# A change to a kernel

A Trainium2 kernel in raw Bass. Each change is traced through the code before it is run; then its result is given, and at the end why.

## The inputs

From the reference program:

~~~python
kernel_name = 'mk_xattn_ffn_d4_seqx_r4_7f59fb'
~~~

The reference program's inputs, by name, type and shape:

~~~text
x: float32 [4, 512, 512]
ctx_1024: float32 [4, 512, 256]
fside_BxSx2_0: float32 [4, 512, 2]
L0_xattn_in_proj_w: float32 [512, 256]
L0_xattn_conv_w: float32 [512, 4]
L0_xattn_conv_b: float32 [512]
L0_xattn_x_proj_w: float32 [48, 512]
L0_xattn_dt_proj_w: float32 [512, 16]
L0_xattn_dt_proj_b: float32 [512]
L0_xattn_A_log: float32 [512, 16]
L0_xattn_D: float32 [512]
L0_ffn_gate_W_packed: int32 [4096, 256]
L0_ffn_gate_scales: float32 [4096, 16]
L0_ffn_up_W_packed: int32 [4096, 256]
L0_ffn_up_scales: float32 [4096, 16]
L0_ffn_down_W_packed: int32 [512, 2048]
L0_ffn_down_scales: float32 [512, 128]
L1_xattn_Wq: float32 [512, 512]
L1_xattn_Wkv: float32 [256, 1024]
L1_xattn_Wout: float32 [512, 512]
L1_xattn_bout: float32 [512]
L1_ffn_w_gate: float32 [2048, 512]
L1_ffn_w_up: float32 [2048, 512]
L1_ffn_w_down: float32 [512, 2048]
L2_xattn_Wq: float32 [128, 256]
L2_xattn_bq: float32 [128]
L2_xattn_Wk: float32 [128, 256]
L2_xattn_bk: float32 [128]
L2_ffn_w1: float32 [2048, 512]
L2_ffn_g1: float32 [512]
L2_ffn_w2: float32 [2048, 512]
L2_ffn_g2: float32 [512]
L2_ffn_w3: float32 [512, 2048]
L2_ffn_g3: float32 [2048]
L3_xattn_in_proj_w: float32 [512, 256]
L3_xattn_conv_w: float32 [512, 1, 4]
L3_xattn_conv_b: float32 [512]
L3_xattn_x_proj_w: float32 [48, 512]
L3_xattn_dt_proj_w: float32 [512, 16]
L3_xattn_dt_proj_b: float32 [512]
L3_xattn_A_log: float32 [512, 16]
L3_xattn_D: float32 [512]
L3_ffn_W_gate: float32 [16, 512]
L3_ffn_W_qkv: float32 [1536, 512]
~~~

## The kernel

This version passes the check below. Parts that the changes do not touch are left out, as marked.

~~~python
from contextlib import ExitStack
import numpy as np
import concourse.bass as bass
from concourse import mybir
F32 = mybir.dt.float32
BF16 = mybir.dt.bfloat16
F16 = mybir.dt.float16
F32R = mybir.dt.float32r
I32 = mybir.dt.int32
ALU = mybir.AluOpType
ACT = mybir.ActivationFunctionType
AX = mybir.AxisListType
P = 128
B, L, D = 4, 512, 512
C = 256
NT = B * L // P
TB = L // P
KD = D // P
KC = C // P
BANK = 512
MAGIC = 1.5 * 2.0 ** 23
class Chain:
    def __init__(self, eng, sem):
        self.eng, self.sem, self.n, self.base = eng, sem, 0, 0
    def did(self, ins):
        ins.then_inc(self.sem, 1)
        self.n += 1
        return self.base + self.n
    def settle(self):
        self.eng.wait_ge(self.sem, self.base + self.n)
    def step(self, ins):
        self.did(ins)
        self.settle()
class Chip:
    def __init__(self, nc, ctx):
        self.nc, self.ctx, self.count = nc, ctx, 0
        self.X = self.sb("X", [P, NT, D])
        self.XN = self.sb("XN", [P, NT, D])
        self.ctxT = self.sb("ctxT", [P, KC, B * L])
        self.ident = self.sb("ident", [P, P])
        self.identb = self.sb("identb", [P, P], BF16)
        self.absmean = self.sb("absmean", [P, 6])
        self.loaded, self.stored = nc.alloc_semaphore("x_loaded"), nc.alloc_semaphore("output_stored")
        self.stores = 0
    def sb(self, name, shape, dt=F32, ctx=None):
        return (ctx or self.ctx).enter_context(self.nc.sbuf_tensor(name, shape, dt))
    def ps(self, name, shape, dt=F32, ctx=None):
        return (ctx or self.ctx).enter_context(self.nc.psum_tensor(name, shape, dt))
    def sem(self, name):
        return self.nc.alloc_semaphore(name)
    def run(self, stage, *args, **kw):
        with self.nc.cleanup_on_exit():
            stage(self, *args, **kw)
        self.nc.all_engine_barrier()
class ScanWeights:
    def __init__(self, chip, name, st, in_w, conv_w, conv_b, x_w, dt_w, dt_b, a_log, d_skip, rows=None, spare=None):
        self.EB, self.R, self.N, self.TAPS = in_w.shape[0] // P, dt_w.shape[1], a_log.shape[1], conv_w.shape[1]
        self.W = self.R + 2 * self.N
        self.in_w, self.x_w, self.dt_w, self.a_log = in_w, x_w, dt_w, a_log
        self.conv_w, self.vectors = conv_w, (conv_b, dt_b, d_skip)
        def sb(n, shape):
            return chip.sb(f"{name}_{n}", shape, F32, st)
        if rows:
# ... lines 64 to 70 stand in the diff
        self.a_in = sb("a_in", [P, self.EB, self.N])
        self.small = sb("small", [P, self.EB, self.TAPS + 3])
        self.s_rows, self.s_small = chip.sem(name + "_rows_loaded"), chip.sem(name + "_small_loaded")
    ROWS, SMALL = 48, 80
    def load_rows(self, sp):
        sp.dma_start(self.in_rows[:], self.in_w.rearrange("(e p) c -> p e c", p=P)).then_inc(self.s_rows, 16)
        sp.dma_start(self.x_rows[:], self.x_w).then_inc(self.s_rows, 16)
        sp.dma_start(self.dt_rows[:], self.dt_w.rearrange("(e p) c -> p e c", p=P)).then_inc(self.s_rows, 16)
    def load_small(self, sp):
        small, taps = self.small, self.TAPS
        sp.dma_start(self.a_in[:], self.a_log.rearrange("(e p) c -> p e c", p=P)).then_inc(self.s_small, 16)
        sp.dma_start(small[:, :, 0:taps], self.conv_w.rearrange("(e p) c -> p e c", p=P)).then_inc(self.s_small, 16)
        for i, v in enumerate(self.vectors):
# ... lines 84 to 97 stand in the diff
                     ).then_inc(self.s_half, 16)
def stage_start(chip, x, ctx_dram, weights, pos, freq, table):
    nc = chip.nc
    X, ctxT, ident = chip.X, chip.ctxT, chip.ident
    with ExitStack() as st:
        cn = chip.sb("ctx_rows", [P, NT, C], F32, st)
        pt = chip.ps("ctx_pt", [P, 2, 4, P], F32, st)
        A = pos.shape[2]
# ... lines 106 to 117 left out
        s_c = chip.sem("start_ctx")
        s_one, s_id, s_idb = chip.sem("start_zero"), chip.sem("start_ident"), chip.sem("start_identb")
# ... lines 120 to 122 left out
        def _(sp):
# ... lines 124 to 128 left out
            sp.dma_start(cn[:], ctx_dram.rearrange("b (t p) c -> p (b t) c", p=P)).then_inc(s_c, 16)
# ... lines 130 to 136 left out
        def _(pool):
            pool.memset(ident[:], 0.0).then_inc(s_one, 1)
            pool.wait_ge(s_one, 1)
# ... lines 140 to 142 left out
        def _(pe):
# ... lines 144 to 150 left out
            pe.wait_ge(s_c, 16)
# ... lines 152 to 193 left out
class Norm:
    def __init__(self, chip, name, st, eps=1e-5):
        self.chip, self.X, self.XN, self.eps = chip, chip.X, chip.XN, eps
        self.statistics = chip.sb(name + "_stats", [P, NT, 6], F32, st)
        self.mv = chip.sb(name + "_mv", [P, NT, 2], F32, st)
        self.std, self.rstd, self.shift = (chip.sb(f"{name}_{n}", [P, NT], F32, st) for n in ("std", "rstd", "shift"))
        self.epst = chip.sb(name + "_eps", [P, 1], F32, st)
        self.s_st, self.s_mv, self.s_eps, self.s_std, self.s_rs, self.s_sh, self.s_xa, self.s_xd = (
            chip.sem(f"{name}_{n}") for n in (
                "stats", "mv", "eps", "std", "rstd", "shift", "xn_act", "xn_dve"))
# ... lines 204 to 217 left out
    def root(self, act):
        act.wait_ge(self.s_eps, 1)
        act.wait_ge(self.s_mv, NT)
        act.activation(self.std[:], self.mv[:, :, 1], ACT.Sqrt, bias=self.epst[:]).then_inc(self.s_std, 1)
# ... lines 222 to 228 left out
    def even_rows(self, dve):
        for t in range(0, NT, 2):
            dve.tensor_scalar(self.XN[:, t, :], self.X[:, t, :], self.mv[:, t, 0:1], self.rstd[:, t:t + 1],
                              ALU.subtract, ALU.mult).then_inc(self.s_xd, 1)
    def odd_rows(self, act):
        act.wait_ge(self.s_sh, 1)
        for t in range(1, NT, 2):
            act.activation(self.XN[:, t, :], self.X[:, t, :], ACT.Identity, bias=self.shift[:, t:t + 1],
                           scale=self.rstd[:, t:t + 1]).then_inc(self.s_xa, 1)
# ... lines 238 to 252 left out
def stage_mamba(chip, name, bc_dram, weights, then=None, given=None):
    nc, X, XN, ctxT, ident = chip.nc, chip.X, chip.XN, chip.ctxT, chip.ident
    EB, R, N, TAPS, W = weights.EB, weights.R, weights.N, weights.TAPS, weights.W
    EH = EB // 2
    FIRST, NB = 1 if given else 0, B + 1 if then else B
    NU = 2 * N
    with ExitStack() as st:
        def sb(n, shape, dt=F32):
            return chip.sb(f"{name}_{n}", shape, dt, st)
# ... lines 262 to 268 stand in the diff
            return (nxt if b == B else weights).small
        skip, taps = sb("skip", [P, EB, P]), sb("taps", [P, EB, TAPS, P])
        xin = sb("xin", [P, EB, TAPS - 1 + L])
        xdbl, positive = sb("xdbl", [W, L]), XN[:, 3 * TB:4 * TB, :]
        u = [sb(f"u{i}", [P, EB, L]) for i in range(2)]
        delta, du = ([[at if given else sb(n + "0", [P, EH, L]), sb(n + "0_second", [P, EH, L])]] for n, at in (
            ("delta", given and given.delta), ("du", given and given.du)))
        for x, n in ((delta, "delta"), (du, "du")):
            x.append([sb(f"{n}1_{h}", [P, EH, L]) for h in range(2)])
        def tiles(x, b, e, count):
            return x[b % 2][e // EH][:, e % EH:e % EH + count, :]
        def tile(x, b, e):
            return x[b % 2][e // EH][:, e % EH, :]
        NH, NA, ND = 4, 3, 4
        dB = [sb(f"dB{i}", [P, EH, L])[:] for i in range(2)]
        dB += [XN[:, 2 * TB + 2 * i:2 * TB + 2 * i + 2, :] for i in range(2)]
        H = sb("H", [P, 2 * NH, L])
        HD, HP = ([H[:, i * NH + r, :] for r in range(NH)] for i in range(2))
        NS = 5
        BC = [sb(f"BC{i}", [P, 2, L]) for i in range(NS)]
        in_rows, x_rows, dt_rows = weights.in_rows, weights.x_rows, weights.dt_rows
# ... lines 290 to 296 stand in the diff
            return sum(own(i) for i in range(n))
        def gate(b):
            return XN[:, b % 2 * TB:(b % 2 + 1) * TB, :]
        s_wt, s_wc = sem("w_transposed"), sem("w_copied")
        s_wg, s_wgc, s_diag, s_park = sem("reweigh"), sem("reweigh_copied"), sem("diagonals"), sem("parked")
        s_given, s_gu = sem("given_second"), sem("given_u")
        s_a, s_skip, s_pad = sem("a"), sem("skip"), sem("padded")
        s_x, s_xin, s_conv, s_u = sem("x_proj_in"), sem("xin"), sem("conv"), sem("u")
# ... lines 305 to 311 stand in the diff
        s_ad, s_ap = sem("added_first"), sem("added_second")
        s_z, s_y0, s_yt, s_add = sem("gate"), sem("y_start"), sem("y_transposed"), sem("added")
        s_yz = [sem("gated_first"), sem("gated_second")]
# ... lines 315 to 323 stand in the diff
        def project_at(b):
            return (3, 4, 5, 6) if b < FIRST else PROJECT
        ITEMS = []
        if not given:
# ... lines 328 to 355 left out
        def _(sp):
            def park(i, h):
                rows = slice(h * EH, (h + 1) * EH)
                here = tiles((delta, du)[i - 1], B, h * EH, EH) if i else u[0][:, rows, :]
                sp.dma_start(parked[i][:, rows, :], here).then_inc(s_park, 16)
            def rows_of(b, k):
                n, src = b * NU + k, bc_parked if b < FIRST else bc_dram[b]
# ... lines 363 to 365 left out
                    sp.wait_ge(s_ho, owned(n - NS + 1))
                sp.dma_start(BC[n % NS][:], src.rearrange("(w n) t -> n w t", w=2)[k % N:k % N + 1].broadcast_to(
                    [P, 2, L])).then_inc(s_bc[n % NS], 16)
            if given:
# ... lines 370 to 376 stand in the diff
                    sp.dma_start(out[0][1][:], parked[i][:, EH:EB, :]).then_inc(s_given, 16)
                sp.dma_start(u[0][:, EH:EB, :], parked[0][:, EH:EB, :]).then_inc(s_gu, 16)
            for b in range(NB):
                if b >= FIRST:
                    sp.wait_ge(s_dblc, b + 1)
                    sp.dma_start(bc_parked if b == B else bc_dram[b], xdbl[R:W, :]).then_inc(s_bcd, 16)
                    sp.wait_ge(s_bcd, 16 * (b + 1 - FIRST))
                if b == B:
                    sp.wait_ge(s_du, NB * EB)
                    sp.wait_ge(s_del, NB * EB)
# ... lines 387 to 397 left out
        def first_weights(pe):
            pe.wait_ge(weights.s_rows, weights.ROWS)
# ... lines 400 to 407 left out
            pe.wait_ge(s_skip, EB)
            pe.wait_ge(s_diag, EB * TAPS)
            pe.wait_ge(s_pad, 2)
        @block.tensor
        def _(pe):
            if given:
                for sem_, count in ((s_x, EB), (s_conv, EB), (s_dbl, 1), (s_dt, EB), (s_sum, EB)):
                    pe.sem_inc(sem_, count)
            else:
                first_weights(pe)
            def free_bank(n):
# ... lines 419 to 423 left out
                elif kind == "project":
                    pe.wait_ge(s_xin, b * EB + i + 1)
                elif kind == "conv":
                    pe.wait_ge(s_u, b * EB + i + 1)
                elif kind == "xdbl":
                    pe.wait_ge(s_dblc, b + 1)
                elif kind == "step":
                    pe.wait_ge(s_relu, b * EB + i + 1)
                elif kind == "sum":
                    pe.wait_ge(s_del, b * EB + i + 1)
                    pe.wait_ge(s_du, b * EB + i + 1)
                else:
                    pe.wait_ge(s_add, b * TB + i + 1)
            def work(kind, b, i):
                out = bank(kind, b, i)
                free_bank(PLACE[kind, b, i])
                if kind == "reweigh":
                    pe.wait_ge(nxt.s_rows, nxt.ROWS)
# ... lines 442 to 457 left out
                elif kind == "conv":
                    pe.wait_ge(s_xin, b * EB + i + 1)
                    if given:
                        pe.wait_ge(s_pad, 2)
                        pe.wait_ge(s_diag, EB * TAPS)
                    elif b == B:
                        pe.wait_ge(s_diag, 2 * EB * TAPS)
                    for k in range(TAPS):
                        m = pe.matmul(out, taps[:, i, k, :], xin[:, i, k:k + L], start=(k == 0), stop=(k == TAPS - 1))
                    m.then_inc(s_conv, 1)
                elif kind == "xdbl":
                    pe.wait_ge(s_u, (b + 1) * EB)
                    for e in range(EB):
                        m = pe.matmul(out[0:W], x_T[:, e, :], u[b % 2][:, e, :], start=(e == 0), stop=(e == EB - 1))
                    m.then_inc(s_dbl, 1)
                elif kind == "step":
                    pe.wait_ge(s_dblc, b + 1)
# ... lines 475 to 484 stand in the diff
                        pe.wait_ge(s_yz[j], 2 * (b + 1))
                    for e in range(EB):
                        m = pe.transpose(out[:, e * P:(e + 1) * P], gate(b)[:, e, i * P:(i + 1) * P], ident[:])
                    m.then_inc(s_yt, 1)
            def y_start(b, h, j):
                if 2 * b + h:
                    pe.wait_ge(s_yz[j], 2 * b + h)
                elif given:
                    pe.wait_ge(s_skip, EB)
                if b < FIRST:
# ... lines 495 to 510 left out
            for b in range(B):
                for k in range(NU):
# ... lines 513 to 518 left out
                    if n >= 2 and k % N != 2:
                        add_pool(n - 2)
                    if k % N == GATED[0]:
                        y_start(b, k // N, 0)
                        add_dve(n - 1)
                    if k % N:
                        add_dve(n)
            for n in range(B * NU - 2, B * NU):
                add_pool(n)
            for item in ITEMS[-TB:]:
# ... lines 529 to 541 stand in the diff
                act.copy(in_T[:], ps_w[:, 0:KC, :]).then_inc(s_wc, 1)
                act.copy(x_T[:], ps_y[:, 0, 0:EB * W].rearrange("p (e w) -> p e w", e=EB)).then_inc(s_wc, 1)
                act.copy(dt_T[:], ps_y[0:R, 1, :]).then_inc(s_wc, 1)
            act.wait_ge(s_pad, 2)
            def reweigh(b, i):
# ... lines 547 to 550 left out
                elif i == KC:
                    act.copy(x_T[:], out[:, 0:EB * W].rearrange("p (e w) -> p e w", e=EB)).then_inc(s_wgc, 1)
                else:
                    act.copy(dt_T[:], out[0:R]).then_inc(s_wgc, 1)
# ... lines 555 to 561 stand in the diff
                act.wait_ge(s_conv, b * EB + e + 1)
                if b == B:
                    act.wait_ge(nxt.s_small, nxt.SMALL)
                if b >= 2:
                    act.wait_ge(s_du, (b - 1) * EB)
                    act.wait_ge(s_y0, EB * (b - 1))
                act.activation(u[b % 2][:, e, :], bank("conv", b, e), ACT.Silu,
                               bias=small(b)[:, e, TAPS:TAPS + 1]).then_inc(s_u, 1)
            def gates(b, h):
# ... lines 571 to 573 left out
                for e in range(h * EH, (h + 1) * EH):
                    t = b * TB + e
                    act.activation(gate(b)[:, e, :], X[:, t, :], ACT.Silu, bias=norm.shift[:, t:t + 1],
                                   scale=norm.rstd[:, t:t + 1]).then_inc(s_z, 1)
            def copy_xdbl(b):
                act.wait_ge(s_dbl, b + 1)
                if b > FIRST:
                    act.wait_ge(s_bcd, 16 * (b - FIRST))
                    act.wait_ge(s_dt, b * EB)
                act.copy(xdbl[:], bank("xdbl", b, 0)[0:W]).then_inc(s_dblc, 1)
            def step(b, e):
                act.wait_ge(s_dt, b * EB + e + 1)
                if b:
                    act.wait_ge(s_sum, b * EB)
                act.activation(tile(delta, b, e), bank("step", b, e), ACT.Abs,
                               bias=small(b)[:, e, TAPS + 1:TAPS + 2]).then_inc(s_ab, 1)
                act.activation(positive[:, e, :], bank("step", b, e), ACT.Relu,
                               bias=small(b)[:, e, TAPS + 1:TAPS + 2]).then_inc(s_relu, 1)
            def exp_part(b, h):
                rows = slice(h * EH, (h + 1) * EH)
# ... lines 594 to 603 stand in the diff
                act.copy(tile(delta, b, e), bank("sum", b, e)).then_inc(s_del, 1)
            if not given:
                for e in range(EB):
                    copy_in(0, e)
                for e in range(EB):
                    silu(0, e)
                copy_xdbl(0)
                for e in range(EB):
                    step(0, e)
# ... lines 613 to 619 stand in the diff
            for b in range(B):
                act.wait_ge(s_del, (b + 1) * EB)
                for k in range(NU):
                    if given and b == 0 and k == ROOT:
                        norm.root(act)
                    if b < FIRST and k == N:
                        act.wait_ge(s_given, 32)
                    if k in (GATES if b < FIRST else SILU):
                        gates(b, (GATES if b < FIRST else SILU).index(k))
                    for i in REWEIGH.get((b, k - REWEIGH_LAG), ()):
                        reweigh(b, i)
                    if b + 1 < NB:
                        if k - LAG in project_at(b):
                            copy_in(b + 1, project_at(b).index(k - LAG))
                        if k in SILU:
                            for e in range(2):
                                silu(b + 1, 2 * SILU.index(k) + e)
                        if k - LAG == XDBL:
                            copy_xdbl(b + 1)
                        if k - LAG in STEP:
# ... lines 640 to 649 stand in the diff
                            act.wait_ge(s_sc, i - NA + 1)
                        act.activation(dA[:, i % NA, :], tile(delta, b, e), ACT.Exp,
                                       scale=a_neg[:, e, k % N:k % N + 1]).then_inc(s_dA, 1)
        @block.gpsimd
        def _(pool):
# ... lines 655 to 657 left out
                pool.wait_ge(s_sc, 2 * n + 2)
                pool.tensor_tensor(HP[n % NH], HP[n % NH], BC[n % NS][:, 1, :], ALU.mult).then_inc(s_hp, 1)
            for b in range(B):
                for k in range(NU):
# ... lines 662 to 668 stand in the diff
                        pool.wait_ge(s_sc, 2 * (n - ND + 1))
                    row = given.B[:] if n < FIRST else BC[n % NS][:, 0:1, :]
                    pool.tensor_tensor(dB[n % ND][:], tiles(du, b, h * EH, EH), row.broadcast_to([P, EH, L]),
                                       ALU.mult).then_inc(s_dB, 1)
                    if n >= 2:
                        product(n - 2)
            for n in range(B * NU - 2, B * NU):
# ... lines 676 to 682 stand in the diff
            def diagonals(e, values):
# ... lines 684 to 708 stand in the diff
                dve.tensor_tensor(tile(du, b, e), bank("sum", b, e), u[b % 2][:, e, :], ALU.mult).then_inc(s_du, 1)
            def gated(half, j):
                b, h = half // 2, half % 2
                dve.wait_ge((s_ad, s_ap)[j], (half + 1) * N)
                dve.wait_ge(s_z, EB * (b + 1))
                at = gate(b)[:, h * EH + j, :]
                dve.tensor_tensor(at, at, ps_y[:, j, :], ALU.mult).then_inc(s_yz[j], 1)
            def add_y(b, t):
                dve.wait_ge(s_yt, b * TB + t + 1)
                at = X[:, b * TB + t, :]
                dve.tensor_tensor(at, at, bank("turn", b, t), ALU.add).then_inc(s_add, 1)
            def first_scan(n):
# ... lines 721 to 725 left out
                dve.tensor_tensor_scan(ps_H[:], dA[:, 2 * n % NA, :], dB[n % ND][:, 0, :], 0.0,
                                       ALU.mult, ALU.add).then_inc(s_sc, 1)
            def second_scan(n, out):
# ... lines 729 to 733 left out
                dve.tensor_tensor_scan(out, dA[:, (2 * n + 1) % NA, :], dB[n % ND][:, 1, :], 0.0,
                                       ALU.mult, ALU.add).then_inc(s_sc, 1)
# ... lines 736 to 740 left out
                dve.tensor_tensor(HD[n % NH], ps_H[:], BC[n % NS][:, 1, :], ALU.mult).then_inc(s_hd, 1)
            def second_product(n):
                dve.wait_ge(s_sc, 2 * n + 2)
                if n >= NH:
# ... lines 745 to 752 stand in the diff
            for b in range(B):
                for k in range(NU):
                    if b < FIRST and MOMENT <= k < MOMENT + NT // 2:
                        norm.moment(dve, 2 * (k - MOMENT))
                        norm.moment(dve, 2 * (k - MOMENT) + 1)
                    if b < FIRST and k == MOMENT + NT // 2:
# ... lines 759 to 778 stand in the diff
                        first_product(n)
                        second_scan(n, ps_H[:])
                        second_product(n)
                    else:
                        second_scan(n, HP[n % NH])
                        first_product(n)
            for j in range(EH):
# ... lines 786 to 788 left out
def transpose_norm(chip, name, xnT, preload=lambda sp: None, rows=False):
    XN, ident = chip.XN, chip.ident
# ... lines 791 to 830 left out
def split_norm_transposed(chip, name, high, low, preload):
    XN, ident = chip.XN, chip.ident
    with ExitStack() as st:
# ... lines 834 to 854 left out
        def _(act):
            norm.root(act)
            norm.odd_rows(act)
            for t in range(NT):
                act.wait_ge(s_t, t + 1)
                act.activation(at(high, t), bank(t), ACT.Copy, scale=X_UP).then_inc(s_h, 1)
        @block.vector
        def _(dve):
# ... lines 863 to 865 left out
            for t in range(NT):
                dve.wait_ge(s_h, t + 1)
                dve.scalar_tensor_tensor(out=at(low, t), in0=bank(t), scalar=X_UP, in1=at(high, t),
                                         op0=ALU.mult, op1=ALU.subtract).then_inc(s_l, 1)
def stage_ffn4(chip, name, parked, compact, table, ternary, gate_w, gate_s, up_w, up_s, down_w, down_s):
    nc, X, XN, ctxT, ident = chip.nc, chip.X, chip.XN, chip.ctxT, chip.ident
    F = gate_w.shape[0]
    G = F // 512
    R = 4
# ... lines 875 to 878 left out
    with ExitStack() as st:
        def sb(n, shape, dt=F32):
            return chip.sb(f"{name}_{n}", shape, dt, st)
        def sem(n):
            return chip.sem(f"{name}_{n}")
# ... lines 884 to 888 left out
        s_V, s_park, s_back = sem("V"), sem("context_parked"), sem("context_back")
        def load(sp, g, first=False):
# ... lines 891 to 901 left out
        spare = ctxT[:].rearrange("p k (i c) -> p (k i) c", c=256)
# ... lines 903 to 910 left out
        V = [XN[:, m * R:(m + 1) * R, :] for m in range(NM)]
        WH, WL = ([[sb(f"w{n}{i}_{m}", [P, R, 512], F16) for m in range(2)] for i in range(2)] for n in "hl")
        DH, DL = ([sb(f"wdown_{n}{i}", [P, R, 512], F32R) for i in range(2)] for n in ("high", "low"))
# ... lines 914 to 922 left out
        s_g, s_u, s_gel, s_int, s_dn = sem("gate"), sem("up"), sem("gelu"), sem("inter"), sem("down")
# ... lines 924 to 929 left out
        s_one, s_aw, s_abs = sem("ones"), sem("absolute_loaded"), sem("absolute")
# ... lines 931 to 934 left out
        TURN_INTO = {(g, q): (g * 14 - 14 + 2 * (q - 9), 2) for g in range(1, G - 1) for q in range(9, SLOTS)}
# ... lines 936 to 940 left out
        def _(sp):
# ... lines 942 to 962 left out
            for g in range(G):
                for q in range(SLOTS):
# ... lines 965 to 969 left out
                    z, count = TURN_INTO.get((g, q), (0, 0))
# ... lines 971 to 981 left out
        def dve_decode(dve, g, step, parked_wait=False):
# ... lines 983 to 1044 left out
        def _(pe):
# ... lines 1046 to 1064 left out
            def weights(g, m):
# ... lines 1066 to 1109 left out
        def _(act):
            act.sem_inc(s_gel, 1)
            act.sem_inc(s_wt, 2)
            def group(g, gb, prepare, first=False):
                for q in range(SLOTS):
# ... lines 1115 to 1119 left out
                    act.activation(gel, ps_g[:], ACT.Gelu_apprx_tanh,
                                   scale=back[gb][:, 0, q % 4:q % 4 + 1]).then_inc(s_gel, 1)
# ... lines 1122 to 1171 left out
        def _(dve):
# ... lines 1173 to 1182 left out
            def thresholds(j):
                _, _, small, factor = ternary[j]
# ... lines 1185 to 1205 left out
            def group(g, gb, prepare, first=False):
                for q in range(SLOTS):
# ... lines 1208 to 1231 left out
                    z, count = TURN_INTO.get((g, q), (0, 0))
# ... lines 1233 to 1254 left out
def stage_mix(chip, name, wq, bq, wk, bk):
    nc, X, XN, ctxT, ident = chip.nc, chip.X, chip.XN, chip.ctxT, chip.ident
    DH = wq.shape[0]
    with ExitStack() as st:
        def sb(n, shape, dt=F32):
            return chip.sb(f"{name}_{n}", shape, dt, st)
        def sem(n):
            return chip.sem(f"{name}_{n}")
        w_rows, wT, bias = sb("w_rows", [DH, 2, C]), sb("wT", [P, 2, KC, DH]), sb("bias", [DH, 2])
        qkT = sb("qkT", [DH, 2, L])
        rows = sb("rows", [P, TB, D])
# ... lines 1266 to 1272 left out
        s_qk, s_qc, s_e, s_top, s_exp, s_inv, s_att = (sem(n) for n in (
            "qk", "qk_copied", "energy", "top", "exp", "inverse", "attention"))
        s_rows, s_t, s_tc, s_o, s_f = (sem(n) for n in ("rows", "t", "t_copied", "out", "folded"))
# ... lines 1276 to 1367 left out
    def __init__(self, nc, name, hd, k_heads, chunks, causal):
        self.H, self.hd, self.KH, self.chunks, self.causal = 16, hd, k_heads, chunks, causal
        self.U = B * (D // hd) // self.H
        self.VH = k_heads
        self.scale = float(hd) ** -0.5
        self.ROWS = len(chunks[0]) * hd
        assert self.ROWS + 2 <= P
        self.q = nc.dram_tensor(name + "_q_parts", (self.U, 3, self.H * hd, L), BF16).ap()
        self.k = nc.dram_tensor(name + "_k_parts", (self.U, 3, self.KH * hd, L), BF16).ap()
        self.v = nc.dram_tensor(name + "_v", (self.U, P, TB, self.VH * (hd + 1)), F32).ap()
        self.m = nc.dram_tensor(name + "_max", (self.U, 2, 2, self.H // 2, L), BF16).ap()
class UnitBuffers:
    def __init__(self, chip, name, hs, st):
        self.hs = hs
        V = hs.hd + 1
        VP = -(-V // 32) * 32
        rows = [hs.ROWS + 2] + [hs.ROWS] * (len(hs.chunks) - 1)
        self.q = [chip.sb(f"{name}_q_{c}", [r, hs.H, L], BF16, st) for c, r in enumerate(rows)]
        self.k = [chip.sb(f"{name}_k_{c}", [r, hs.KH, L], BF16, st) for c, r in enumerate(rows)]
        self.v = chip.sb(name + "_v", [P, TB, hs.KH * V + VP - V], F32, st)
        self.s_in = chip.sem(name + "_stack")
        self.parts = sum(len(c) for c in hs.chunks) + 1
        self.loads = 2 * self.parts - 1
    def load(self, sp, u, part=None):
# ... lines 1392 to 1403 left out
def attention_core(chip, name, hs, first, add, spare, out=None, parked=None, restore=None):
    nc, X, XN, ident, identb = chip.nc, chip.X, chip.XN, chip.ident, chip.identb
    U, H, hd, KH, NCH, ROWS = hs.U, hs.H, hs.hd, hs.KH, len(hs.chunks), hs.ROWS
    V = hd + 1
# ... lines 1408 to 1410 left out
    NB = 3
# ... lines 1412 to 1414 left out
        def sb(n, shape, dt=F32):
            return chip.sb(f"{name}_{n}", shape, dt, st)
        def sem(n):
            return chip.sem(f"{name}_{n}")
# ... lines 1419 to 1437 left out
        s_one, s_mask = sem("ones"), sem("mask")
# ... lines 1439 to 1462 left out
        def tile(u, g, p, e, j):
            return (pairs(u, g, p) * G + e) * 2 + j
# ... lines 1465 to 1715 left out
def stage_attention(chip, name, hs, table, wq, wkv, wout, bout):
    nc, X, XN, ctxT, ident = chip.nc, chip.X, chip.XN, chip.ctxT, chip.ident
    V = hs.hd + 1
    NH = D // hs.hd
    x_dram = nc.dram_tensor(name + "_x", (P, NT, D), F32).ap()
    s_park, s_back = chip.sem(name + "_x_parked"), chip.sem(name + "_x_back")
# ... lines 1722 to 1728 left out
        def sb(n, shape, dt=F32, c=st):
            return chip.sb(f"{name}_{n}", shape, dt, c)
        def sem(n):
            return chip.sem(f"{name}_{n}")
        W, wv, s_w = {"q": sb("wq", [P, KD, D]), "k": sb("wk", [P, KC, D])}, sb("wv", [P, KC, D]), sem("w")
# ... lines 1734 to 1756 left out
        s_one, s_pv, s_vc = sem("ones"), sem("v"), sem("v_copied")
# ... lines 1758 to 1879 left out
        w, bias = chip.sb(name + "_w", [P, KD, D], F32, st), chip.sb(name + "_bias", [P, D], F32, st)
# ... lines 1881 to 1910 left out
def stage_routed_attention(chip, name, hs, w_gate, w_qkv, out):
    nc, X, XN, ident = chip.nc, chip.X, chip.XN, chip.ident
    NH, hd = w_gate.shape[0], hs.hd
    V = hd + 1
# ... lines 1915 to 1917 left out
        def sb(n, shape, dt=F32):
            return chip.sb(f"{name}_{n}", shape, dt, st)
        def sem(n):
            return chip.sem(f"{name}_{n}")
# ... lines 1922 to 1974 left out
        s_g, s_ch, s_top, s_e = sem("g"), sem("chain"), sem("gtop"), sem("gexp")
# ... lines 1976 to 2123 left out
    def __init__(self, chip, name, st, gains):
        self.gains = gains[0:2]
        self.rows = chip.sb(name + "_rows", [1, 2, D], F32, st)
        self.first = chip.sb(name + "_first", [P, D], F32, st)
        self.one = chip.sb(name + "_one", [1, P], F32, st)
        self.spread = chip.ps(name + "_spread", [P, 2, D], F32, st)
        self.s_rows, self.s_one, self.s_spread, self.s_first = (
            chip.sem(f"{name}_{n}") for n in ("rows", "one", "spread", "first"))
# ... lines 2132 to 2142 left out
def ternary_weights(chip, name, mats, first, wT, wscale, gained, peak, squares, xqT):
    nc = chip.nc
    with ExitStack() as st:
        def sb(n, shape, dt=F32):
            return chip.sb(f"{name}_{n}", shape, dt, st)
        def sem(n):
            return chip.sem(f"{name}_{n}")
# ... lines 2150 to 2162 left out
        s_ch, s_ln, s_t, s_cp = sem("chain"), sem("ln"), sem("t"), sem("copied")
# ... lines 2164 to 2271 left out
def quantised_input(chip, name, gained, wscale, m, squares, xqT, gsc):
    nc, XN = chip.nc, chip.XN
# ... lines 2274 to 2280 left out
    with ExitStack() as st:
        def sb(n, shape, dt=F32):
            return chip.sb(f"{name}_{n}", shape, dt, st)
        def sem(n):
            return chip.sem(f"{name}_{n}")
# ... lines 2286 to 2291 left out
        s_c, s_r, s_t, s_cp = sem("chain"), sem("r"), sem("t"), sem("copied")
# ... lines 2293 to 2363 left out
def stage_bitffn(chip, name, mats, first, gains=None, ahead=lambda sp: None):
    nc, X, XN = chip.nc, chip.X, chip.XN
# ... lines 2366 to 2369 left out
    with ExitStack() as st0:
# ... lines 2371 to 2380 left out
        st = st0.enter_context(ExitStack())
        def sb(n, shape, dt=F32):
            return chip.sb(f"{name}_{n}", shape, dt, st)
        def sem(n):
            return chip.sem(f"{name}_{n}")
# ... lines 2386 to 2400 left out
        s_g, s_u, s_sig, s_h = sem("gate"), sem("up"), sem("act"), sem("h")
        s_hg, s_ss, s_rt, s_c, s_q = sem("h_gained"), sem("squares"), sem("root"), sem("chain"), sem("quantised")
# ... lines 2403 to 2454 left out
        def _(act):
            act.sem_inc(s_sig, 2)
            act.sem_inc(s_hc, 1)
            def gate(t, c, p):
# ... lines 2459 to 2462 left out
                act.activation(sig[c % 2][:], ps_g[:, c % 2, :], ACT.Silu if gains else ACT.Sigmoid,
                               scale=gsel[p][:, 0:1]).then_inc(s_sig, 1)
            def root(t, p):
                if gains:
# ... lines 2467 to 2472 left out
                    act.activation(sm[p][:, 1:2], sm[p][:, 0:1], ACT.Sqrt, scale=1.0 / F,
                                   bias=eps[:]).then_inc(s_rt, 1)
# ... lines 2475 to 2510 left out
        def _(dve):
# ... lines 2512 to 2521 left out
            def chunk(t, p, c):
                n = t * NC + c
                dve.wait_ge(s_u, n + 1)
# ... lines 2525 to 2531 left out
            def quantise(t, p, part):
# ... lines 2533 to 2558 left out
                else:
                    ch.settle()
                    dve.wait_ge(s_ht, t + 1)
                    dve.tensor_scalar(hq[p][:], r1, -MAGIC, 127.0, ALU.add, ALU.min).then_inc(s_q, 1)
            def fold(t, p):
                dve.wait_ge(s_d, t + 3)
                x = X[:, bass.ds(t, 1), :].rearrange("p o d -> p (o d)")
                dve.scalar_tensor_tensor(out=x, in0=ps_d[:], scalar=dsc[p][:], in1=x,
                                         op0=ALU.mult, op1=ALU.add).then_inc(s_f, 1)
            def tile(t, p, last=False, first=False):
                for c in range(NC):
                    if c < 3:
                        quantise(t, p, c)
                    if not last:
                        chunk(t + 1, 1 - p, c)
                if not first:
                    fold(t - 1, 1 - p)
                if not last:
                    pick(t + 2, p)
# ... lines 2578 to 2590 left out
def mamba_args(a, layer):
    names = ("in_proj_w", "conv_w", "conv_b", "x_proj_w", "dt_proj_w", "dt_proj_b", "A_log", "D")
    got = [a[f"{layer}_xattn_{n}"] for n in names]
    if len(got[1].shape) == 3:
        got[1] = got[1].rearrange("e o t -> e (o t)")
    return got
def build(nc, a, out):
    with ExitStack() as ctx:
        chip = Chip(nc, ctx)
        bc = nc.dram_tensor("bc_rows", (B, 32, L), F32).ap()
        ready = [nc.dram_tensor(f"ready_{n}", (P, 4, L), F32).ap() for n in ("u", "delta", "du")]
        bc_ready = nc.dram_tensor("bc_ready", (32, L), F32).ap()
        compact = nc.dram_tensor("rope_rows", (2, P, P), F32).ap()
        table = nc.dram_tensor("rope_spread", (2, P, B * L), F32).ap()
        with ExitStack() as held:
            weights = ScanWeights(chip, "m0", held, *mamba_args(a, "L0"))
            chip.run(stage_start, a["x"], a["ctx_1024"], weights, a["fside_BxSx2_0"], a["freq"], compact)
            later = ScanWeights(chip, "m0_next", held, *mamba_args(a, "L3"), rows=weights)
            chip.run(stage_mamba, "m0", bc, weights, then=(later, ready, bc_ready))
        names = ("gate_W_packed", "gate_scales", "up_W_packed", "up_scales", "down_W_packed", "down_scales")
        parked = nc.dram_tensor("ctx_parked", (P, KC, B * L), F32).ap()
        weights = [a["L1_ffn_w_" + n] for n in ("gate", "up", "down")] + [a["L2_ffn_w" + n] for n in "123"]
        signs = [nc.dram_tensor(f"ternary{j}", w.shape, BF16).ap() for j, w in enumerate(weights)]
        rules = [(1e-5, 0.5)] * 3 + [(1e-8, float(np.arctanh(0.5)))] * 3
        ternary = [(w, t, *rule) for w, t, rule in zip(weights, signs, rules)]
        chip.run(stage_ffn4, "f0", parked, compact, table, ternary, *[a["L0_ffn_" + n] for n in names])
        heads = Heads(nc, "a1", D // 32, 16, ONE_PASS, False)
        names = ("Wq", "Wkv", "Wout", "bout")
        chip.run(stage_attention, "a1", heads, table, *[a["L1_xattn_" + n] for n in names])
# ... lines 2620 to 2629 stand in the diff
_INS = ['x',
        'ctx_1024',
        'fside_BxSx2_0',
        'L0_xattn_in_proj_w',
# ... lines 2634 to 2673 left out
def kernel(**inputs):
# ... lines 2675 to 2680 left out
    for name in _INS:
        a = _np.ascontiguousarray(inputs[name])
        arrays[f"in_{name}_dram"] = a
        args[name] = nc.dram_tensor(f"in_{name}_dram", a.shape, _mybir.dt.from_np(a.dtype), kind="ExternalInput").ap()
    half = 4
# ... lines 2686 to 2690 left out
    args["freq"] = nc.dram_tensor("in_freq_dram", freq.shape, _mybir.dt.float32, kind="ExternalInput").ap()
# ... lines 2692 to 2695 left out
~~~

## The check

Each version is built for the chip and then run in the instruction-level simulator with its race detector on. The run must end, and the outputs must be finite and agree with the reference within bounds. A version can fail by a data race, a semaphore race, a deadlock, NaN or inf, wrong values, a read of memory that it has not written, or a refusal by the build. The simulator fills memory that was never written with NaN and refuses most reads of bytes that still belong to an earlier tile.

## Change 1, to the kernel above

~~~diff
--- before.py
+++ after.py
@@ -64,7 +64,8 @@
             self.in_rows, self.x_rows, self.dt_rows = rows.in_rows, rows.x_rows, rows.dt_rows
         elif spare is not None:
             self.in_rows = spare[:, 1:3, :].rearrange("p t (two c) -> p (t two) c", two=2)
-            self.x_rows, self.dt_rows = spare[0:self.W, 0, :], sb("dt_rows", [P, self.EB, self.R])
+            self.x_rows, self.dt_rows = spare[0:self.W, 0, :], spare[:, 3, 0:self.EB * self.R].rearrange(
+                "p (e r) -> p e r", r=self.R)
         else:
             self.in_rows, self.x_rows = sb("in_rows", [P, self.EB, C]), sb("x_rows", [self.W, self.EB * P])
             self.dt_rows = sb("dt_rows", [P, self.EB, self.R])
@@ -84,14 +85,13 @@
             sp.dma_start(small[:, :, taps + i:taps + i + 1], v.rearrange("(e p o) -> p e o", p=P, o=1),
                          allow_slow_non_contiguous=True).then_inc(self.s_small, 16)
 class FirstHalf:
-    def __init__(self, chip, name, st, parked, bc_parked, a_log, half):
-        self.parked, self.bc_parked, self.a_log, self.half = parked, bc_parked, a_log, half
+    def __init__(self, chip, name, st, weights, parked, bc_parked, half):
+        self.weights, self.parked, self.bc_parked, self.half = weights, parked, bc_parked, half
         self.delta, self.du = (chip.sb(f"{name}_early_{n}", [P, half, L], F32, st) for n in ("delta", "du"))
         self.B = chip.sb(name + "_early_B", [P, 1, L], F32, st)
-        self.a_in = chip.sb(name + "_early_a", [P, 2 * half, a_log.shape[1]], F32, st)
         self.s_half = chip.sem(name + "_early")
     def load(self, sp):
-        sp.dma_start(self.a_in[:], self.a_log.rearrange("(e p) c -> p e c", p=P)).then_inc(self.s_half, 16)
+        self.weights.load_small(sp)
         for i, out in ((1, self.delta), (2, self.du)):
             sp.dma_start(out[:], self.parked[i][:, 0:self.half, :]).then_inc(self.s_half, 16)
         sp.dma_start(self.B[:], self.bc_parked[0:1].rearrange("(o n) t -> n o t", o=1).broadcast_to([P, 1, L])
@@ -262,7 +262,7 @@
         def sem(n):
             return chip.sem(f"{name}_{n}")
         in_T, x_T, dt_T = sb("in_T", [P, KC, EB * P]), sb("x_T", [P, EB, W]), sb("dt_T", [R, EB * P])
-        a_in, a_neg = given.a_in if given else weights.a_in, sb("a_neg", [P, EB, N])
+        a_in, a_neg = weights.a_in, sb("a_neg", [P, EB, N])
         parked, bc_parked = then[1:] if then else (given.parked, given.bc_parked) if given else (None, None)
         nxt = then[0] if then else weights
         def small(b):
@@ -290,7 +290,7 @@
         norm = Norm(chip, name + "_norm", st)
         ps_y, ps_w = chip.ps(name + "_y", [P, EH, L], F32, st), chip.ps(name + "_w", [P, 2, L], F32, st)
         dA, ps_H = chip.ps(name + "_dA", [P, NA, L], F32, st), chip.ps(name + "_H_bank", [P, L], F32, st)
-        OWN = (9,)
+        OWN = (5, 12)
         def own(n):
             return n % N in OWN
         def owned(n):
@@ -305,7 +305,7 @@
         s_dbl, s_dblc, s_bcd = sem("xdbl"), sem("xdbl_copied"), sem("bc_stored")
         s_relu = sem("relu")
         s_dt, s_ab, s_e, s_ln = sem("dt"), sem("dt_abs"), sem("dt_exp"), sem("dt_ln")
-        s_c, s_err, s_sum, s_del, s_du = sem("dve_chain"), sem("log_error"), sem("summed"), sem("delta"), sem("du")
+        s_one, s_back, s_sum, s_del, s_du = sem("one_more"), sem("one_less"), sem("summed"), sem("delta"), sem("du")
         s_bc = [sem(f"bc_loaded{i}") for i in range(NS)]
         s_dA, s_dB, s_sc = sem("dA"), sem("dB"), sem("scanned")
         s_hd, s_hp, s_ho = sem("product_dve"), sem("product_pool"), sem("product_own")
@@ -315,9 +315,10 @@
         block = st.enter_context(nc.Block())
         GATED = (1, 3)
         PROJECT, TURN, CONV, XDBL, STEP = (0, 1, 2, 3), (5, 6, 11, 12), (7, 8, 9, 10), 13, (16, 17, 18, 19)
-        SILU, EXP, LOG, ERROR, SUM = (10, 13), (21, 22), (22, 23), (22, 24), (23, 24, 26, 27)
-        LAG, TIMES_U, COPY_SUM = 3, 2, 4
-        DIAGONAL, MOMENT, ROOT, INVERSE, GATES = 1, 4, 13, 13, (15, 17)
+        SILU, EXP, ONE, BACK, LOG = (10, 13), (21, 22), (22, 23), (23, 24), 24
+        SUM, TIMES_U, COPY_SUM = (24, 25, 27, 28), (26, 27, 29, 30), (28, 29, 31, 31)
+        LAG = 3
+        DIAGONAL, MOMENT, ROOT, INVERSE, GATES = 3, 1, 11, 11, (13, 15)
         REWEIGH = {(0, 1): (0, 1), (0, 2): (2, 3)} if given else {(2, k): (i,) for i, k in enumerate((20, 21, 22, 25))} if then else {}
         REWEIGH_LAG = 1 if given else 3
         DIAGONALS = {(0, DIAGONAL + e): e for e in range(EB)} if given else {(2, 20 + e): e for e in range(EB)} if then else {}
@@ -370,7 +371,6 @@
                 for k in range(NS - 1):
                     rows_of(0, k)
                 sp.dma_start(u[0][:, 0:EH, :], parked[0][:, 0:EH, :]).then_inc(s_gu, 16)
-                weights.load_small(sp)
                 weights.load_rows(sp)
                 rows_of(0, NS - 1)
                 for out, i in ((du, 2), (delta, 1)):
@@ -475,10 +475,11 @@
                     pe.matmul(out, dt_T[:, i * P:(i + 1) * P], xdbl[0:R, :], start=True, stop=True).then_inc(s_dt, 1)
                 elif kind == "sum":
                     pe.wait_ge(s_relu, b * EB + i + 1)
+                    pe.wait_ge(s_back, 2 * b + i // EH + 1)
                     pe.wait_ge(s_ln, 2 * b + i // EH + 1)
-                    pe.wait_ge(s_err, 2 * b + i // EH + 1)
-                    pe.matmul(out, ident[:], tile(delta, b, i), start=True, stop=False)
+                    pe.matmul(out, ident[:], xin[:, i, TAPS - 1:], start=True, stop=False)
                     pe.matmul(out, ident[:], tile(du, b, i), start=False, stop=False)
+                    pe.matmul(out, ident[:], tile(delta, b, i), start=False, stop=False)
                     pe.matmul(out, ident[:], positive[:, i, :], start=False, stop=True).then_inc(s_sum, 1)
                 else:
                     for j in range(EH):
@@ -529,13 +530,10 @@
                 work(*item)
         @block.scalar
         def _(act):
-            if given:
-                act.wait_ge(given.s_half, 64)
-            else:
-                act.wait_ge(weights.s_small, weights.SMALL)
+            act.wait_ge(weights.s_small, weights.SMALL)
             act.activation(a_neg[:], a_in[:], ACT.Exp).then_inc(s_a, 1)
             if given:
-                for sem_, count in ((s_xin, EB), (s_u, EB), (s_dblc, 1), (s_ab, EB), (s_relu, EB), (s_e, 2), (s_ln, 2), (s_del, EB)):
+                for sem_, count in ((s_xin, EB), (s_u, EB), (s_dblc, 1), (s_ab, EB), (s_relu, EB), (s_e, 2), (s_one, 2), (s_back, 2), (s_ln, 2), (s_del, EB)):
                     act.sem_inc(sem_, count)
             else:
                 act.wait_ge(s_wt, 1)
@@ -555,7 +553,7 @@
             def copy_in(b, e):
                 act.wait_ge(s_x, b * EB + e + 1)
                 if b:
-                    act.wait_ge(s_err, 2 * b)
+                    act.wait_ge(s_sum, b * EB)
                     act.wait_ge(s_conv, b * EB)
                 act.copy(xin[:, e, TAPS - 1:], bank("project", b, e)).then_inc(s_xin, 1)
             def silu(b, e):
@@ -594,10 +592,19 @@
                 act.wait_ge(s_ab, b * EB + (h + 1) * EH)
                 act.wait_ge(s_conv, (b + 1) * EB)
                 act.activation(xin[:, rows, TAPS - 1:], tiles(delta, b, h * EH, EH), ACT.Exp, scale=-1.0).then_inc(s_e, 1)
-            def log_part(b, h):
+            def one_more(b, h):
                 rows = slice(h * EH, (h + 1) * EH)
                 act.wait_ge(s_e, 2 * b + h + 1)
-                act.activation(tiles(delta, b, h * EH, EH), xin[:, rows, TAPS - 1:], ACT.Ln, bias=1.0).then_inc(s_ln, 1)
+                act.activation(tiles(du, b, h * EH, EH), xin[:, rows, TAPS - 1:], ACT.Identity, bias=1.0).then_inc(s_one, 1)
+            def one_less(b, h):
+                rows = slice(h * EH, (h + 1) * EH)
+                act.wait_ge(s_one, 2 * b + h + 1)
+                act.activation(tiles(du, b, h * EH, EH), tiles(du, b, h * EH, EH), ACT.Identity, scale=-1.0, bias=1.0).then_inc(s_back, 1)
+            def log_part(b):
+                act.wait_ge(s_e, 2 * (b + 1))
+                for h in range(2):
+                    act.activation(tiles(delta, b, h * EH, EH), xin[:, h * EH:(h + 1) * EH, TAPS - 1:], ACT.Ln,
+                                   bias=1.0).then_inc(s_ln, 1)
             def copy_sum(b, e):
                 act.wait_ge(s_sum, b * EB + e + 1)
                 act.wait_ge(s_du, b * EB + e + 1)
@@ -613,7 +620,10 @@
                 for h in range(2):
                     exp_part(0, h)
                 for h in range(2):
-                    log_part(0, h)
+                    one_more(0, h)
+                for h in range(2):
+                    one_less(0, h)
+                log_part(0)
                 norm.root(act)
                 for e in range(EB):
                     copy_sum(0, e)
@@ -640,10 +650,26 @@
                             step(b + 1, STEP.index(k - LAG))
                         if k in EXP:
                             exp_part(b + 1, EXP.index(k))
-                        if k in LOG:
-                            log_part(b + 1, LOG.index(k))
-                        if k - COPY_SUM in SUM:
-                            copy_sum(b + 1, SUM.index(k - COPY_SUM))
+                        if k in ONE:
+                            one_more(b + 1, ONE.index(k))
+                        if k in BACK:
+                            one_less(b + 1, BACK.index(k))
+                        if k == LOG:
+                            log_part(b + 1)
+                        for e in range(EB):
+                            if k == COPY_SUM[e]:
+                                copy_sum(b + 1, e)
+                    if given and b == 0 and k == 1:
+                        for e in range(EB):
+                            act.activation(skip[:, e, :], ident[:], ACT.Copy,
+                                           scale=weights.small[:, e, TAPS + 2:TAPS + 3]).then_inc(s_skip, 1)
+                    if (b, k) in DIAGONALS:
+                        act.wait_ge(nxt.s_small, nxt.SMALL)
+                        if then:
+                            act.wait_ge(s_conv, B * EB)
+                        e = DIAGONALS[b, k]
+                        for i in range(TAPS):
+                            act.activation(taps[:, e, i, :], ident[:], ACT.Copy, scale=nxt.small[:, e, i:i + 1]).then_inc(s_diag, 1)
                     for j in range(EH):
                         i, e = 2 * (b * NU + k) + j, k // N * EH + j
                         if i >= NA:
@@ -662,7 +688,7 @@
                     n, h = b * NU + k, k // N
                     pool.wait_ge(s_du, b * EB + (h + 1) * EH)
                     if b < FIRST and k % N == 0:
-                        pool.wait_ge(s_given if h else given.s_half, 32 if h else 64)
+                        pool.wait_ge(s_given if h else given.s_half, 32 if h else 48)
                     if n >= FIRST:
                         pool.wait_ge(s_bc[n % NS], 16 * (n // NS + 1))
                     if n >= ND:
@@ -676,7 +702,6 @@
                 product(n)
         @block.vector
         def _(dve):
-            ch = Chain(dve, s_c)
             dve.memset(xin[:, :, 0:TAPS - 1], 0.0).then_inc(s_pad, 1)
             dve.wait_ge(s_a, 1)
             dve.tensor_scalar(a_neg[:], a_neg[:], -1.0, None, ALU.mult).then_inc(s_pad, 1)
@@ -684,25 +709,18 @@
                 for k in range(TAPS):
                     dve.tensor_scalar(taps[:, e, k, :], ident[:], values[:, e, k:k + 1], None, ALU.mult).then_inc(s_diag, 1)
             dve.wait_ge(weights.s_small, weights.SMALL)
-            for e in range(EB):
-                dve.tensor_scalar(skip[:, e, :], ident[:], weights.small[:, e, TAPS + 2:TAPS + 3], None,
-                                  ALU.mult).then_inc(s_skip, 1)
-                if not given:
+            if not given:
+                for e in range(EB):
+                    dve.tensor_scalar(skip[:, e, :], ident[:], weights.small[:, e, TAPS + 2:TAPS + 3], None,
+                                      ALU.mult).then_inc(s_skip, 1)
                     diagonals(e, weights.small)
             if given:
-                for sem_, count in ((s_err, 2), (s_du, EB)):
-                    dve.sem_inc(sem_, count)
+                dve.sem_inc(s_du, EB)
             dve.wait_ge(s_pad, 2)
             if given:
                 norm.begin(dve)
             else:
                 norm.moments(dve)
-            def log_error(b, h):
-                rows = slice(h * EH, (h + 1) * EH)
-                ex, t = xin[:, rows, TAPS - 1:], tiles(du, b, h * EH, EH)
-                dve.wait_ge(s_e, 2 * b + h + 1)
-                ch.step(dve.tensor_scalar(t, ex, 1.0, -1.0, ALU.add, ALU.add))
-                dve.tensor_tensor(t, ex, t, ALU.subtract).then_inc(s_err, 1)
             def times_u(b, e):
                 dve.wait_ge(s_sum, b * EB + e + 1)
                 dve.wait_ge(s_u, b * EB + e + 1)
@@ -745,8 +763,6 @@
                     dve.wait_ge(s_ap, n - NH + 1)
                 dve.tensor_tensor(HP[n % NH], ps_H[:], BC[n % NS][:, 1, :], ALU.mult).then_inc(s_ho, 1)
             if not given:
-                for h in range(2):
-                    log_error(0, h)
                 norm.inverse(dve)
                 for e in range(EB):
                     times_u(0, e)
@@ -759,20 +775,13 @@
                         norm.aggregate(dve)
                     if b < FIRST and k == INVERSE:
                         norm.inverse(dve)
-                    if (b, k) in DIAGONALS:
-                        if then:
-                            dve.wait_ge(nxt.s_small, nxt.SMALL)
-                            dve.wait_ge(s_conv, B * EB)
-                        diagonals(DIAGONALS[b, k], nxt.small)
                     if k % N in GATED and b * 2 + k // N:
                         gated(b * 2 + k // N - 1, GATED.index(k % N))
                     if b and k - 2 in TURN:
                         add_y(b - 1, TURN.index(k - 2))
                     if b + 1 < NB:
-                        if k in ERROR:
-                            log_error(b + 1, ERROR.index(k))
-                        if k - TIMES_U in SUM:
-                            times_u(b + 1, SUM.index(k - TIMES_U))
+                        if k in TIMES_U:
+                            times_u(b + 1, TIMES_U.index(k))
                     n = b * NU + k
                     first_scan(n)
                     if own(n):
@@ -2620,10 +2629,10 @@
         chip.run(stage_bitffn, "f1", signs[0:3], 0)
         chip.run(stage_mix, "a2", *[a["L2_xattn_" + n] for n in ("Wq", "bq", "Wk", "bk")])
         with ExitStack() as held:
-            early = FirstHalf(chip, "m3", held, ready, bc_ready, a["L3_xattn_A_log"], 2)
+            weights = ScanWeights(chip, "m3", held, *mamba_args(a, "L3"), spare=chip.XN[:, 3 * TB:4 * TB, :])
+            early = FirstHalf(chip, "m3", held, weights, ready, bc_ready, 2)
             chip.run(stage_bitffn, "f2", signs[3:6], 3, [a["L2_ffn_g" + n] for n in "123"], ahead=early.load)
-            chip.run(stage_mamba, "m3", bc, ScanWeights(chip, "m3", held, *mamba_args(a, "L3"),
-                                                           spare=chip.XN[:, 3 * TB:4 * TB, :]), given=early)
+            chip.run(stage_mamba, "m3", bc, weights, given=early)
         heads = Heads(nc, "f3", D // 16, 1, TWO_PASSES, True)
         chip.run(stage_routed_attention, "f3", heads, a["L3_ffn_W_gate"], a["L3_ffn_W_qkv"], out)
         chip.run(stage_end, out)
~~~

### Trace

1. The hunks in order.
   - `dt_rows` for the `spare` case moves into XN tile 15.
   - `FirstHalf` loses `a_in`. Its `load` now calls `weights.load_small` and posts three `s_half` DMAs.
   - `a_in` always comes from `weights`.
   - `OWN` becomes (5, 12).
   - `s_c` and `s_err` go; `s_one` and `s_back` arrive.
   - The slots LOG/SUM/TIMES_U/COPY_SUM and MOMENT/ROOT/INVERSE/GATES/DIAGONAL are renumbered; ONE and BACK are new.
   - SP in the mamba stage drops `load_small`.
   - PE's sum has four matmuls.
   - ACT swaps its start wait and gains `one_more`, `one_less`, a joint `log_part`, the given-case `skip`, and later `taps`.
   - Pool's `s_half` wait becomes 48.
   - DVE loses `log_error` and those diagonals.
   - `build` makes the `ScanWeights` before f2.

2. `dt_rows` in `spare[:, 3, 0:EB * R]`. Can it meet another user of XN 15? `gate` uses XN 0..7, `dB` uses 8..11, and `positive` uses 12..15. ACT's `step(1, e)` writes `positive` only after `act.wait_ge(s_dt, b * EB + e + 1)`. That step matmul uses `dt_T`, which ACT copied from the reweigh's transposes of `dt_rows`, and those come earlier in PE order. The Trainium skill's TensorE page says matmuls complete in program order, so the read is over. `load_rows` still runs inside the mamba stage, after f2's use of XN. Closed.

3. Semaphore totals. `load_small` issues `a_in`, the taps and three vectors: 5 × 16 = 80 = `SMALL`. `s_half` receives delta, du and B: 48, which matches Pool's new count. The weights object exists before `ahead=early.load` is called, and its buffers live in `held`, as `FirstHalf`'s do. `early_a` (one `a_in`-sized buffer) leaves f2 while `a_in` and a small vector tile enter, so growth is about a hundred bytes per partition.

4. The removed `act.wait_ge(given.s_half, 64)`. It covered `a_in`, but also `delta`, `du` and `B`. Which ACT reads went with it? In the given case `delta[0][0]` is `given.delta`. ACT at b=0, k=0, j=0 runs `act.activation(dA[:, i % NA, :], tile(delta, b, e), ACT.Exp, ...)` with e=0, so `tile` gives `given.delta[:, 0, :]`. The writer is `sp.dma_start(out[:], self.parked[i][:, 0:self.half, :]).then_inc(self.s_half, 16)`, issued in f2.

5. What does ACT wait on before that read now?
   - `weights.s_small` ≥ 80 covers five other DMAs, issued before delta. It says nothing about delta.
   - `s_pad` ≥ 2 comes from DVE's memset and the negation; DVE's only printed wait before those increments is `s_a`.
   - `act.wait_ge(s_del, (b + 1) * EB)` is met by ACT's own `act.sem_inc` in the given branch.
   - For i = 0, 1, 2 the `s_sc` wait is skipped, since NA=3.
   - `s_given` ≥ 32 comes only at k == N and concerns the second halves.

   Pool's wait on `s_half` 48 is on another queue and reaches ACT only through DVE scans, that is, from i=3 on. So i=0 and i=1 (k=0) and i=2 (k=1) read delta with no printed edge from its DMA.

6. Could the stage boundary close it? `run` ends with `self.nc.all_engine_barrier()`, which orders engines. The DMA page says DMAs are asynchronous, that completion is not FIFO per issuing engine, and that the full semaphore count is the ordering an author has. Pool still waits on `s_half` after that same barrier. Whether f2's left-out lines wait on `s_half` is not shown; the Trainium skill does not say that a barrier drains DMAs. On the printed lines the read is unordered.

7. The new softplus. `one_more` writes du = fl(1 + ex), `one_less` gives 1 − du, and PE sums ex + (1 − fl(1 + ex)) + ln(1 + ex) + relu, the same correction as before. PE waits `s_back` and `s_ln`, and ACT waits `s_e` and `s_one` between its own steps. In the given case both new counters start at 2, so b=1, h=0 waits for 3, which is right.

8. du overwritten by ACT instead of DVE. At (b, 22) the target buffer was last read by Pool for batch b−1. ACT has by then passed `s_sc` counts for about n = b·32 + 20, and those scans follow all Pool products of b−1. `xin` overwritten in `copy_in` waits `s_sum` b·EB, after the sum matmuls that read it, and `s_conv` b·EB, after the conv matmuls. Ordered.

9. Slot order, for a cycle. Sum e=2 at PE k=27 may need the bank that `copy_sum(0)` frees at ACT k=28. ACT reaches k=28 after i=55, needing `s_sc` 53, the first scan of n=26. That DVE step needs PE adds of about n=22, already issued. `times_u(0)` is at DVE k=26. At k=31 `copy_sum(3)` needs DVE k=30 and PE k=28, both behind it. The bank placement lines are left out. No cycle appears.

10. Diagonals and skip on ACT. Given: `skip` at k=1 comes before that trip's exponentials, and PE's `y_start` waits `s_skip` EB. Taps are written at k=3..6 and conv starts at 7 with `s_diag` waited. In m0, ACT adds to `s_diag` after `s_conv` B·EB, later than PE's first wait for EB·TAPS, so the two increment sources never meet one wait. The operands are SBUF tiles with a `[P, 1]` scale, which ACTIVATE accepts.

11. `OWN` and norm slots. `owned` and `own` are functions, so counts follow. DVE's second product waits `s_ap` n−3, an add PE makes two trips earlier. Moments run k=1..8, the aggregate is at 9, root and inverse at 11, and gates at 13 and 15, before `gated` at 17.

12. Weighing. One edge is missing: ACT's first exponentials of m3 read `early.delta` while its DMA is ordered only by `s_half`, on which ACT no longer waits. This holds on every schedule as printed; an unseen wait on `s_half` in f2 could supply it. The forecast is a data race in SBUF reported by the detector.

Verdict before the run: it fails with a data race (chance of passing: 24 in 100).

### Result

The version failed with a data race.

~~~text
RaceCondition: Single-core race (core 0)
READ(m3_early_delta) without proper synchronization with prior op WRITE(m3_early_delta) that updates m3_early to 16, but this READ only waited on m3_early >= 0 since its last clear or decrement (885 increments before that are not counted). The prior op is SDMA packets on HWDGE queue of SP (qSPDynamicHW) engines 0,1,2,3,4,5,6,7,8,9,10,11,12,13,14,15 (#753 on engine 0).
Prior Instruction I-27754 :  SP DMACopy out=[dt.float32@m3_early_delta_set:[[1024, 128], [1, 1024]]] in=[dt.float32@ready_delta_set:[[2048, 128], [1, 1024]]] queue=qSPDynamicHW mode=Copy oob_is_err=True cce_op=AluOpType.bypass single_packet=False ant_dge_precooked=True  update:S[m3_early]+=16
Current Instruction I-30171 : ACT Activation wait:S[m3_delta]>=4 out=[dt.float32@m3_dA_set:[[1536, 128], [1, 512]]] in=[dt.float32@m3_early_delta_set:[[1024, 128], [1, 512]], 0, dt.float32@m3_a_neg_set:[[64, 128], [1, 1]], 0] func=ActivationFunctionType.Exp  update:S[m3_dA]++1
~~~

## Trying a fix

Steps 4 and 5 found this: `READ(m3_early_delta)` is ACT's `dA` exponential, whose printed wait is `S[m3_delta]>=4`, while the DMA on SP's queue updates `m3_early`. ACT must regain `s_half` at 48, the count Pool uses, once before its loop.

~~~diff
--- before.py
+++ after.py
@@ -533,4 +533,6 @@
             act.wait_ge(weights.s_small, weights.SMALL)
             act.activation(a_neg[:], a_in[:], ACT.Exp).then_inc(s_a, 1)
+            if given:
+                act.wait_ge(given.s_half, 48)
             if given:
                 for sem_, count in ((s_xin, EB), (s_u, EB), (s_dblc, 1), (s_ab, EB), (s_relu, EB), (s_e, 2), (s_one, 2), (s_back, 2), (s_ln, 2), (s_del, EB)):
~~~

Three DMAs add 16 each, so 48 means that delta, du and B have all landed before any ACT read of `given.delta` or later ACT write of `given.du`. All three are issued in f2, ahead of this wait, so no cycle arises, and no buffer grows. The remaining risk is a second fault later in m3, in the reordered slots or the left-out bank placement; the printed counts speak against one. Chance of passing: 84 in 100.

The patched version passed the check.

The run confirms that one ACT wait for `given.s_half` at 48 removes the race; the patched version was not run on a chip. The patch cures the fault with a real edge. It also holds back the `act.sem_inc` calls that follow it; by the printed waits, a place just before the first `dA` exponential would also do. The rest of the change stays.

## Why change 1 failed

The rule comes from the DMA skill page: data has landed only once the completion semaphore's full increment has arrived, and that count is the ordering an author has for an engine that reads the data.

Before the change, ACT's opening `act.wait_ge(given.s_half, 64)` supplied the edge for `a_in`, `delta`, `du` and `B` together. `a_in` moved to `s_small`; the other three did not.

On a chip (not run) nothing orders the read either. The load is issued back in f2, so it has likely landed long before; harm is possible but unproven.

The trace in hindsight. The forecast was right, by the right cause. Steps 4 and 5 decided it. Step 10 is false at "the two increment sources never meet one wait": `pe.wait_ge(s_diag, 2 * EB * TAPS)` counts EB·TAPS from DVE plus EB·TAPS from ACT. Its ordering conclusion stands, since PE waited for DVE's share first. These numbers recount: 5 × 16 = 80, 3 × 16 = 48, i=55 needing 53. The message settles step 6's doubt: no wait in f2 and no barrier supplied the edge. Steps 9 and 11 lean on left-out PE and bank lines; the patched version passed, so the check found no second fault behind the first.

To carry over. When a wait is replaced because one of its loads moved to another semaphore, list every load the old count covered and find, for each of those buffers that the engine still reads or writes, an edge that reaches the engine before its first access, by its own wait or through another engine's.
